# A change to a kernel

A Trainium2 kernel in raw Bass. Each change is traced through the code before it is run; then its result is given, and at the end why.

## The inputs

The reference program's inputs, by name, type and shape:

~~~text
x: float32 [32, 64, 256]
cond_1024: float32 [32, 256]
mask_BxS_ik0: int32 [32, 64]
L0_cond_norm_w: float32 [256]
L0_cond_scale_w: float32 [256, 256]
L0_cond_scale_b: float32 [256]
L0_cond_shift_w: float32 [256, 256]
L0_cond_shift_b: float32 [256]
L0_cond_qkv_w: float32 [768, 256]
L0_cond_proj_w: float32 [256, 256]
L0_cond_proj_b: float32 [256]
L0_cond_mlp_w1: float32 [2048, 256]
L0_cond_mlp_b1: float32 [2048]
L0_cond_mlp_w2: float32 [256, 1024]
L0_cond_mlp_b2: float32 [256]
~~~

## The kernel

This version passes the check below. Parts that the changes do not touch are left out, as marked.

~~~python
from contextlib import ExitStack
import concourse.bass as bass
from concourse import mybir
F32 = mybir.dt.float32
F32R = mybir.dt.float32r
I32 = mybir.dt.int32
ALU = mybir.AluOpType
ACT = mybir.ActivationFunctionType
AX_X = mybir.AxisListType.X
P = 128
BATCH, SEQ, C = 32, 64, 256
HEADS = 16
D = C // HEADS
F = 4 * C
TILES = 4
GTOK = TILES * P
GROUPS = BATCH * SEQ // GTOK
BT = P // SEQ
BG = TILES * BT
NT = GROUPS * TILES
CK = C // P
HC = HEADS // CK
FJ = F // P
PAIRS = HEADS // 2
ROWS = 4
R = P // ROWS
SCALE = float(D) ** -0.5
EPS = 1e-6
MASKED = -1.0e30
DOWN_LAG = 3
WCH = 1024
# ... lines 32 to 34 left out
W_COLS = W2_AT + FJ * C
W_STARTS = (0, WCH, *range(W1_AT, W_COLS, WCH))
W_ENDS = W_STARTS[1:] + (W_COLS,)
W_CHUNKS = len(W_STARTS)
SCALE_B, SHIFT_B, NORM_W, MLP_B1 = 0, CK, 2 * CK, 3 * CK
VEC_COLS = 3 * CK + 2 * FJ
def block_kernel(nc, x, cond_t, mask, weights, proj_w, mod_w, vecs, rows, out):
    x_v = x.rearrange("(g t p) c -> g p t c", g=GROUPS, t=TILES)
    out_v = out.rearrange("(n p) c -> n p c", p=P)
    with ExitStack() as ctx:
        def sb(name, shape, dt=F32):
            return ctx.enter_context(nc.sbuf_tensor(name, shape, dt))
        def ps(name, shape):
            return ctx.enter_context(nc.psum_tensor(name, shape, F32))
        def sem(name):
            return ctx.enter_context(nc.semaphore(name))
        w_hi = sb("w_hi", [P, W_COLS], F32R)
        w_lo = sb("w_lo", [P, W_COLS], F32R)
        w_raw = sb("w_raw", [P, 2, WCH])
        w_pr = sb("w_pr", [P, CK, C])
        vec = sb("vec", [P, VEC_COLS])
        proj_b = sb("proj_b", [P, C])
        mlp_b2 = sb("mlp_b2", [P, C])
        ident = sb("ident", [P, P])
        ident_r = sb("ident_r", [P, P], F32R)
        head_rows = sb("head_rows", [P, HC])
        head_eo = sb("head_eo", [P, 2])
        row_of = sb("row_of", [P, R])
        row_pair = sb("row_pair", [P, BT * CK])
        sel = sb("sel", [P, CK, BT, SEQ], F32R)
        neg_half = sb("neg_half", [P, TILES])
        cond = sb("cond", [P, CK, BATCH])
        scale_b1 = sb("scale_b1", [P, CK])
# ... lines 68 to 74 stand in the diff
        seq_scale = sb("seq_scale", [P, 1])
        exp_tab = sb("exp_tab", [P, 2, NT])
        x_in = sb("x_in", [P, TILES, C])
        x_nrm = sb("x_nrm", [P, TILES, C])
        x_res = sb("x_res", [P, TILES, C])
        x_ssq = sb("x_ssq", [P, TILES])
        x_pow = sb("x_pow", [P, TILES])
        x_inv = sb("x_inv", [P, TILES])
        x1 = sb("x1", [P, TILES, C])
# ... lines 84 to 93 left out
        by_head = sb("by_head", [P, CK, BG, 2, SEQ])
# ... lines 95 to 101 stand in the diff
        head_ones = sb("head_ones", [P, 2, D])
        ones_m = sb("ones_m", [P, 4, D])
        sum_inv = sb("sum_inv", [P, CK * P])
        o_t = sb("o_t", [P, CK, P])
        gate = sb("gate", [P, 2, GTOK])
# ... lines 107 to 109 left out
        gate_tanh = w_raw[:, :, 0:GTOK]
        p_t = w_raw[:, :, GTOK:2 * GTOK].rearrange("p f (j q) -> p f j q", q=P)
# ... lines 112 to 119 stand in the diff
        ps_m = ps("ps_m", [P, 2, 512])
        wqk = [w[:, QK_AT:V_AT].rearrange("p (k n) -> p k n", k=CK) for w in (w_hi, w_lo)]
# ... lines 122 to 129 left out
        ps_proj = ps_c[:, 0, 2 * P:2 * P + C]
        max_at = lambda n: ps_c[:, 1, 2 * P:3 * P] if n < 2 else ps_m[:, 0, 0:P]
# ... lines 132 to 152 stand in the diff
        st_done, first_exp_done = sem("st_done"), sem("first_exp_done")
        mask_tab_done, mask_tab_copied = sem("mask_tab_done"), sem("mask_tab_copied")
# ... lines 155 to 158 left out
        v_done, v_copied = sem("v_done"), sem("v_copied")
# ... lines 160 to 171 left out
        ps_m_read = sem("ps_m_read")
# ... lines 173 to 178 stand in the diff
        def v_bank(g, t):
            return (ps_m if is0(g) else ps_c)[:, t // 2, (t % 2) * C:(t % 2 + 1) * C]
        def k_bank(g, c):
            return ps_m[:, c, :] if g == 1 else ps_a[:, 2 + c, :]
# ... lines 183 to 216 stand in the diff
                for t in range(TILES):
                    n = TILES * g + t
                    sp.wait_ge(ps_m_read, n + 2)
                    dst = out_v[n] if isinstance(n, int) else out_v[bass.ds(n, 1)].rearrange("a p c -> (a p) c")
                    sp.dma_start(dst, y[:, t, :]).then_inc(y_free, 16)
# ... lines 222 to 228 left out
        def _(pe):
            def product(dst, lhs, rhs, lhs_at, rhs_at, n):
                for k in range(n):
                    for a, b in PARTS:
                        last = pe.matmul(dst, lhs[a][:, k, lhs_at], rhs[b][:, k, rhs_at],
# ... lines 234 to 242 stand in the diff
                for s in range(2):
                    for m in range(CK):
                        for k in range(CK):
                            last = pe.matmul(ps_m[:, s, m * BATCH:(m + 1) * BATCH],
                                             mod_sb[:, s, k, m * P:(m + 1) * P], cond[:, k, :],
# ... lines 248 to 273 stand in the diff
                for t in range(TILES):
                    pe.wait_ge(x_normed, TILES * g + t + 1)
                    for c in range(CK):
                        last = pe.transpose(bank[:, c, t * P:(t + 1) * P], x_nrm[:, t, c * P:(c + 1) * P], ident[:])
                        if t == TILES - 1:
                            last.then_inc(xt_done, 1)
            def k_proj(g, chunks=range(CK)):
# ... lines 281 to 286 stand in the diff
            def q_proj(g, chunks=range(CK)):
                pe.wait_ge(h1_scaled, CK * g + CK)
                if g == 1:
                    pe.wait_ge(first_exp_done, TILES)
                for c in chunks:
                    product(ps_a[:, c, :], wqk, h1, slice(c * P, (c + 1) * P), slice(0, GTOK), CK).then_inc(q_done, 1)
            def v_proj(g, tiles):
# ... lines 294 to 310 stand in the diff
                        s = r * R + BT * n + b
                        pe.matmul(ps_a[:, r, b * P:(b + 1) * P], ident_r[row_tile(r), s:s + 1].broadcast_to([R, P]),
                                  mask_row[row_tile(r), :].unsqueeze(1).broadcast_to([R, CK, SEQ]),
                                  start=(b == 0), stop=False)
                for c in range(CK):
                    for b in range(BT):
                        for r in range(ROWS):
                            at = slice(t * P + b * SEQ, t * P + (b + 1) * SEQ)
                            last = pe.matmul(ps_a[:, r, b * P + c * SEQ:b * P + (c + 1) * SEQ],
                                             by_head[row_tile(r), c, BT * t + b].rearrange("p h q -> p (h q)"),
                                             plain[row_tile(r), c, at], start=False,
                                             stop=(c == CK - 1 and b == BT - 1))
# ... lines 323 to 340 stand in the diff
                        for r in range(ROWS):
                            at = slice(t * P + b * SEQ, t * P + (b + 1) * SEQ)
# ... lines 343 to 345 left out
                                             start=False, stop=(c == CK - 1))
                last.then_inc(st_done, 1)
            def first_p_times_v(n):
# ... lines 349 to 355 stand in the diff
                    pe.wait_ge(x1_done, n)
# ... lines 357 to 425 left out
            def projection(g, t):
                n = TILES * g + t
                pe.wait_ge(o_done, n + 1)
                if is0(n):
                    pe.wait_ge(pr_loaded, 16)
                for k in range(CK):
                    last = pe.matmul(ps_proj, o_t[:, k, :], w_pr[:, k, :], start=(k == 0), stop=(k == CK - 1))
                last.then_inc(proj_done, 1)
# ... lines 434 to 493 left out
            def stage_x(g, m, more):
                lead = g == 1
                for t in range(TILES):
# ... lines 497 to 512 left out
                    if t == 3:
                        if m == 0:
                            wait_w_lo(pe, W_CHUNKS - 2)
                            wait_w_lo(pe, W_CHUNKS - 1)
                        mlp_down(m, 0, range(early(more)))
                    projection(g, t)
# ... lines 519 to 555 stand in the diff
                scores(1, 1)
# ... lines 557 to 576 left out
            pe.wait_ge(ident_ready, 2)
# ... lines 578 to 584 stand in the diff
            q_proj(0)
# ... lines 586 to 592 stand in the diff
                stage_y(g, g - 1, True)
# ... lines 594 to 598 left out
        def _(act):
            act.dma_start(cond[:], cond_t).then_inc(cond_loaded, 16)
            act.dma_start(mod_sb, mod_w).then_inc(mod_loaded, 16)
            act.wait_ge(consts_ready, 1)
            act.activation(table_warm[:], neg_half[:, 0:1], ACT.Exp)
# ... lines 604 to 619 stand in the diff
                act.wait_ge(x_squared, TILES * g + TILES)
                for t in tiles:
                    act.activation(x_nrm[:, t, :], x_in[:, t, :], ACT.Copy, scale=x_inv[:, t:t + 1])\
                        .then_inc(x_normed, 1)
            def h1_parts(g):
                if not is0(g):
                    act.wait_ge(v_done, TILES * g)
                for c in range(CK):
                    act.wait_ge(h1_full, CK * g + c + 1)
                    act.activation(h1_hi[:, c, :], h_full[:, c, :], ACT.Copy).then_inc(h1_hi_done, 1)
            def h2_parts(g, chunks=range(CK)):
                if not is0(g):
                    act.wait_ge(up_done, FJ * g)
# ... lines 633 to 649 stand in the diff
                    act.wait_ge(v_done, t // 2 * 2 + 2)
                    act.activation(v_m[:, t, :, 0:4:3, :], v_bank(0, t).rearrange("p (j h d) -> p j h d", j=PAIRS, h=2),
# ... lines 652 to 670 stand in the diff
                    for e in range(2):
                        act.activation(by_head[:, c, :, e, :], k_bank(g, c).rearrange("p (s k) -> p s k", k=SEQ), ACT.Copy,
                                       scale=head_eo[:, e:e + 1]).then_inc(k_copied, 1)
            def q_copy(g, chunks=range(CK)):
                for c in chunks:
                    act.wait_ge(q_done, CK * g + c + 1)
# ... lines 677 to 698 left out
            def x1_squares(g, t):
                n = TILES * g + t
                act.wait_ge(x1_done, n + 1)
                if not is0(g):
                    act.wait_ge(x1t_done, CK * g)
                act.activation(x1_nrm[:, t, :], x1[:, t, :], ACT.Square, scale=1.0 / 16.0,
                               accum_out=x1_ssq[:, t:t + 1]).then_inc(x1_squared, 1)
            def x1_norm(g, t):
                act.wait_ge(x1_inverted, TILES * g + t + 1)
                act.wait_ge(x1_squared, TILES * g + t + 1)
                act.activation(x1_nrm[:, t, :], x1[:, t, :], ACT.Copy, scale=x1_inv[:, t:t + 1])\
                    .then_inc(x1_normed, 1)
# ... lines 711 to 718 stand in the diff
                act.activation(gate[:, j % 2, :], bank[:, 0, :], ACT.Identity, bias=half_b1[:, j:j + 1], scale=0.5)\
                    .then_inc(gate_read, 1)
            def g_first(m, j):
                n = FJ * m + j
                act.wait_ge(g_done, n + 1)
                act.activation(g_hi[:, j, :], gate[:, j % 2, :], ACT.Copy).then_inc(g_hi_done, 1)
            def stage_x(g, m, more):
                lead = g == 1
                for t in range(TILES):
# ... lines 728 to 746 left out
                    if more and t == 1:
                        x_squares(g + 1)
# ... lines 749 to 781 stand in the diff
# ... lines 782 to 800 left out
            x_squares(0)
# ... lines 802 to 813 stand in the diff
# ... lines 814 to 824 left out
        def _(pool):
# ... lines 826 to 830 left out
            def x_power(g):
                if not is0(g):
                    pool.wait_ge(x_inverted, g)
# ... lines 834 to 844 stand in the diff
                pool.tensor_tensor(s_v, s_v, s_max[:, t % 2, :].unsqueeze(2).broadcast_to([P, HEADS, SEQ]),
                                   ALU.subtract).then_inc(max_subtracted, 1)
            def x1_power(g, t):
                n = TILES * g + t
                pool.wait_ge(x1_squared, n + 1)
                if not is0(g):
                    pool.wait_ge(x1_inverted, n - TILES + 1)
                pool.tensor_tensor(x1_pow[:, t:t + 1], x1_ssq[:, t:t + 1], neg_half[:, t:t + 1], ALU.pow)\
                    .then_inc(x1_powed, 1)
            def y_bias(g, t):
# ... lines 855 to 860 stand in the diff
                pool.tensor_tensor(g_lo[:, j, :], gate[:, j % 2, :], g_hi[:, j, :].bitcast(F32), ALU.subtract)\
                    .then_inc((g_lo_even, g_lo_odd)[j % 2], 1)
            def qk_split_lo(h, done):
                half = slice(h * C, (h + 1) * C)
                raw = w_raw[:, 0, :].rearrange("p (k n) -> p k n", k=CK)
                pool.tensor_tensor(wqk[1][:, :, half], raw[:, :, half], wqk[0][:, :, half].bitcast(F32), ALU.subtract)\
                    .then_inc(done, 1)
# ... lines 868 to 874 stand in the diff
# ... lines 875 to 883 left out
            def v_cleared(t):
# ... lines 885 to 904 stand in the diff
                x_bias(1)
            def stage_y(g, more):
                x1_power(g, TILES - 1)
                if more:
                    x_bias(g + 1)
# ... lines 910 to 926 stand in the diff
# ... lines 927 to 933 left out
        def _(dve):
# ... lines 935 to 939 left out
            def heads_and_rows():
# ... lines 941 to 952 left out
                dve.tensor_scalar(sel[:], row_pair[:].rearrange("p (b c) -> p c b", c=CK).unsqueeze(3)
                                  .broadcast_to([P, CK, BT, SEQ]), -1.0, None, ALU.mult).then_inc(consts_built, 1)
                dve.wait_ge(zeroed, 4)
                for hp in range(2):
                    dve.memset(head_ones[hp * SEQ:(hp + 1) * SEQ, hp, :], 1.0)
# ... lines 958 to 982 stand in the diff
                    dve.tensor_scalar(scale_w[:, m, :], ps_m[:, 0, m * BATCH:(m + 1) * BATCH], scale_b1[:, m:m + 1], 0.1,
                                      ALU.add, ALU.max).then_inc(mod_step, 1)
                dve.wait_ge(mod_step, CK + 2)
# ... lines 986 to 991 stand in the diff
                                             vec[:, SHIFT_B + m:SHIFT_B + m + 1], None, ALU.add)
                    last.then_inc(ps_m_read if m == CK - 1 else mod_step, 1)
                dve.wait_ge(ps_m_read, 1)
                dve.wait_ge(mod_step, 3 * CK + 1)
            def x_norms_first():
# ... lines 997 to 1003 stand in the diff
            seqs = lambda ap: ap.rearrange("p (b k) -> p b k", b=BG)
            def adaln_scaled(g, src, src_done, scaled):
                for c in range(CK):
                    dve.wait_ge(src_done, CK * g + c + 1)
                    dve.tensor_tensor(seqs(h_full[:, c, :]), seqs(src[:, c, :]), by_seq(scale_w, g, c), ALU.mult)\
                        .then_inc(scaled, 1)
            def adaln_shifted(g, scaled, full):
                for c in range(CK):
                    dve.wait_ge(scaled, CK * g + c + 1)
                    dve.tensor_tensor(seqs(h_full[:, c, :]), seqs(h_full[:, c, :]), by_seq(shift, g, c), ALU.add)\
                        .then_inc(full, 1)
# ... lines 1015 to 1022 left out
            def adaln1(g, bank=ps_a):
                if isinstance(g, int) and g < 2:
                    pass
                else:
                    dve.wait_ge(h2_lo_done, CK * (g - 1))
                adaln(g, bank, xt_done, h1_scaled, h1_full)
            def h1_second(g, chunks=range(CK)):
                adaln_second(g, h1_hi, h1_hi_done, h1_lo, h1_lo_done, chunks)
# ... lines 1031 to 1036 left out
            def first_scores_max(n):
                top = first_max[:, n % 2]
                dve.wait_ge(first_s_done, n + 1)
                if n > 1:
                    dve.wait_ge(max_split, n - 1)
                dve.tensor_reduce(top, ps_a[:, :, 0:2 * P].rearrange("p r (a k) -> p r a k", k=SEQ), AX_X, ALU.max)\
                    .then_inc(first_max_done, 1)
                dve.wait_ge(first_max_done, n + 1)
                if n > 0:
                    dve.wait_ge(maxt_done, n)
                dve.tensor_copy(m_hl[:, :, 0:BT * CK], top).then_inc(max_hi, 1)
                dve.wait_ge(max_hi, n + 1)
                dve.tensor_tensor(m_hl[:, :, BT * CK:2 * BT * CK], top, m_hl[:, :, 0:BT * CK].bitcast(F32),
                                  ALU.subtract).then_inc(max_split, 1)
# ... lines 1051 to 1093 left out
            def x_clamp(g):
                if not is0(g):
                    dve.wait_ge(x_normed, TILES * g)
                dve.wait_ge(x_powed, g + 1)
                dve.tensor_scalar(x_inv[:], x_pow[:], 1.0 / EPS, None, ALU.min).then_inc(x_inverted, 1)
            def x1_clamp(g, t):
                n = TILES * g + t
                if not is0(g):
                    dve.wait_ge(x1_normed, n - TILES + 1)
                dve.wait_ge(x1_powed, n + 1)
                dve.tensor_scalar(x1_inv[:, t:t + 1], x1_pow[:, t:t + 1], 1.0 / EPS, None, ALU.min)\
                    .then_inc(x1_inverted, 1)
# ... lines 1106 to 1126 left out
            def stage_x(g, m, more):
                lead = g == 1
                for t in range(TILES):
# ... lines 1130 to 1149 left out
                    if not lead:
# ... lines 1151 to 1173 stand in the diff
                x1_clamp(0, 3)
# ... lines 1175 to 1203 left out
            heads_and_rows()
# ... lines 1205 to 1217 stand in the diff
# ... lines 1218 to 1259 left out
~~~

## The check

Each version is built for the chip and then run in the instruction-level simulator with its race detector on. The run must end, and the outputs must be finite and agree with the reference within bounds. A version can fail by a data race, a semaphore race, a deadlock, NaN or inf, wrong values, a read of memory that it has not written, or a refusal by the build. The simulator fills memory that was never written with NaN and refuses most reads of bytes that still belong to an earlier tile.

## Change 1, to the kernel above

~~~diff
--- before.py
+++ after.py
@@ -68,7 +68,6 @@
         scale_w = sb("scale_w", [P, CK, BATCH])
         shift = sb("shift", [P, CK, BATCH])
         mask_raw = sb("mask_raw", [P, SEQ], I32)
-        mask_is = sb("mask_is", [P, SEQ])
         mask_row = sb("mask_row", [P, SEQ], F32R)
         mask_bias = sb("mask_bias", [P, SEQ])
         all_masked = sb("all_masked", [P, 1])
@@ -95,7 +94,7 @@
         plain = sb("plain", [P, CK, GTOK])
         s_max = sb("s_max", [P, 2, HEADS])
         m_hl = sb("m_hl", [P, ROWS, R], F32R)
-        m_t = sb("m_t", [P, P], F32R)
+        m_t = sb("m_t", [P, 2, P], F32R)
         s_sb = sb("s_sb", [P, 2, HEADS * SEQ])
         mask_add = sb("mask_add", [P, NT, SEQ])
         v_diag = sb("v_diag", [P, TILES, PAIRS, BT, 2, D])
@@ -112,8 +111,9 @@
         first_p = s_sb[:].rearrange("p i (r c h q) -> p i r c h q", r=ROWS, c=CK, h=2)
         v_m = v_diag[:].rearrange("p t j b h d -> p t j (b h) d")
         first_max = s_max[:].rearrange("p i (r j) -> p i r j", r=ROWS)
-        cond_tanh = y[:, 0, 0:CK * BATCH].rearrange("p (k b) -> p k b", k=CK)
-        table_warm = y[:, 1, 0:1]
+        cond_tanh = sum_inv[:, 0:CK * BATCH].rearrange("p (k b) -> p k b", k=CK)
+        table_warm = o_t[:, 0, 0:1]
+        raw_bufs = [w_raw[:, 0], w_raw[:, 1], gate[:].rearrange("p i n -> p (i n)"), y[:].rearrange("p t c -> p (t c)")]
         mod_sb = s_sb[:, 1, :].rearrange("p (s k n) -> p s k n", s=2, k=CK)
         ps_a = ps("ps_a", [P, ROWS, 512])
         ps_c = ps("ps_c", [P, 2, 512])
@@ -132,21 +132,23 @@
         ps_spt = ps_a[:].rearrange("p r (a w k) -> p (r a) w k", a=4, w=2)
         PARTS = ((0, 0), (0, 1), (1, 0))
         vec_loaded, rows_loaded, cond_loaded = sem("vec_loaded"), sem("rows_loaded"), sem("cond_loaded")
-        mask_loaded, mod_loaded = sem("mask_loaded"), sem("mod_loaded")
-        w_loaded = [sem("w_loaded_even"), sem("w_loaded_odd")]
+        mask_first_loaded, mask_loaded, mod_loaded = sem("mask_first_loaded"), sem("mask_loaded"), sem("mod_loaded")
+        w_loaded = [sem("w_loaded_0"), sem("w_loaded_1"), sem("w_loaded_2"), sem("w_loaded_3")]
         w_hi_done = sem("w_hi_done")
         wk_lo_done, w_lo_done = sem("wk_lo_done"), sem("w_lo_done")
         ident_ready, consts_ready = sem("ident_ready"), sem("consts_ready")
         consts_built, mask_step, mod_step = sem("consts_built"), sem("mask_step"), sem("mod_step")
+        mask_row_ready = sem("mask_row_ready")
         exp_tab_done, exp_tab_ready = sem("exp_tab_done"), sem("exp_tab_ready")
         cond_silu, mod_done, heads_ready = sem("cond_silu"), sem("mod_done"), sem("heads_ready")
         zeroed = sem("zeroed")
         half_b1_ready, cond_tanh_done = sem("half_b1_ready"), sem("cond_tanh_done")
-        x_loaded, x_squared, x_powed = sem("x_loaded"), sem("x_squared"), sem("x_powed")
+        x_first_loaded, x_loaded, x_squared, x_powed = sem("x_first_loaded"), sem("x_loaded"), sem("x_squared"), sem("x_powed")
         x_inverted, x_normed, x_biased = sem("x_inverted"), sem("x_normed"), sem("x_biased")
         xt_done, h1_scaled, h1_full = sem("xt_done"), sem("h1_scaled"), sem("h1_full")
         h1_hi_done, h1_lo_done = sem("h1_hi_done"), sem("h1_lo_done")
         k_done, k_copied, q_done, q_copied = sem("k_done"), sem("k_copied"), sem("q_done"), sem("q_copied")
+        q_last_copied = sem("q_last_copied")
         first_s_done, first_max_done = sem("first_s_done"), sem("first_max_done")
         max_hi, max_split = sem("max_hi"), sem("max_split")
         maxt_done, maxt_copied = sem("maxt_done"), sem("maxt_copied")
@@ -173,6 +175,13 @@
         y_free = sem("y_free")
         block = ctx.enter_context(nc.Block())
         is0 = lambda g: isinstance(g, int) and g == 0
+        def x_src(g):
+            return x1 if is0(g) else x_in
+        def wait_x(eng, g):
+            if is0(g):
+                eng.wait_ge(x_first_loaded, 16)
+            else:
+                eng.wait_ge(x_loaded, 16 * g)
         def wait_w_lo(eng, s):
             eng.wait_ge(w_lo_done, s + 1)
         last_banks = [ps_a[:, 2, 0:C], ps_a[:, 3, 0:C], ps_c[:, 0, 0:C], ps_c[:, 1, 0:C]]
@@ -183,34 +192,37 @@
         def k_count(g):
             return CK + 2 * CK * g
         def q_count(g):
-            return 2 * CK + CK * g
+            return 2 * CK - 1 + CK * g
         def row_tile(r):
             return slice(r * R, (r + 1) * R)
         @block.sync
         def _(sp):
             def load_x(g):
-                if not is0(g):
+                if is0(g):
+                    sp.dma_start(x1[:], x_v[0]).then_inc(x_first_loaded, 16)
+                    return
+                if g > 1:
                     sp.wait_ge(x_normed, TILES * g)
                     sp.wait_ge(x_biased, TILES * g)
-                src = x_v[g] if isinstance(g, int) else x_v[bass.ds(g, 1)].rearrange("a p t c -> (a p) t c")
-                sp.dma_start(x_in[:], src).then_inc(x_loaded, 16)
+                sp.dma_start(x_in[:], x_v[g]).then_inc(x_loaded, 16)
             def load_w(s):
-                if s >= 2:
-                    wait_w_lo(sp, s - 2)
+                if s >= 4:
+                    wait_w_lo(sp, s - 4)
                 at, end = W_STARTS[s], W_ENDS[s]
-                sp.dma_start(w_raw[:, s % 2, 0:end - at], weights[:, at:end]).then_inc(w_loaded[s % 2], 16)
+                sp.dma_start(raw_bufs[s % 4][:, 0:end - at], weights[:, at:end]).then_inc(w_loaded[s % 4], 16)
             load_x(0)
             sp.dma_start(vec[:], vecs).then_inc(vec_loaded, 16)
+            sp.dma_start(mask_raw[row_tile(0), :], mask).then_inc(mask_first_loaded, 16)
             load_w(0)
             load_w(1)
+            load_x(1)
+            load_w(2)
+            for r in range(1, ROWS):
+                sp.dma_start(mask_raw[row_tile(r), :], mask).then_inc(mask_loaded, 16)
             sp.dma_start(proj_b[:], rows[0:1, :].broadcast_to([P, C])).then_inc(rows_loaded, 16)
-            for r in range(ROWS):
-                sp.dma_start(mask_raw[row_tile(r), :], mask).then_inc(mask_loaded, 16)
+            load_w(3)
             sp.dma_start(mlp_b2[:], rows[1:2, :].broadcast_to([P, C])).then_inc(y_free, 16)
             sp.dma_start(w_pr[:], proj_w).then_inc(pr_loaded, 16)
-            for s in range(2, 4):
-                load_w(s)
-            load_x(1)
             for s in range(4, W_CHUNKS):
                 load_w(s)
             def store_y(g):
@@ -234,9 +246,9 @@
                                          start=(k == 0 and (a, b) == PARTS[0]),
                                          stop=(k == n - 1 and (a, b) == PARTS[-1]))
                 return last
-            def keep_warm(n, bank=ps_c):
+            def keep_warm(n, dst=ps_c[:, 1, 3 * P:4 * P]):
                 for _ in range(n):
-                    pe.matmul(bank[:, 1, 3 * P:4 * P], ident[:], ident[:], start=True, stop=True)
+                    pe.matmul(dst, ident[:], ident[:], start=True, stop=True)
             def modulation():
                 pe.wait_ge(cond_silu, 1)
                 pe.wait_ge(mod_loaded, 16)
@@ -248,26 +260,28 @@
                                              start=(k == 0), stop=(k == CK - 1))
                     last.then_inc(mod_done, 1)
             def exp_table():
-                pe.wait_ge(mask_step, 5)
+                pe.wait_ge(mask_step, 4)
+                pe.wait_ge(ps_m_read, 1)
                 for b in range(BT):
                     rows_ = slice(b * SEQ, (b + 1) * SEQ)
                     mine = ident[0:BATCH, 0:BATCH].rearrange("s (n b) -> s b n", b=BT)[:, b, :]
-                    pe.matmul(ps_c[rows_, 0, 0:NT], mask_bias[0:BATCH, :], mine, start=True, stop=True)
-                    last = pe.matmul(ps_c[rows_, 0, NT:2 * NT], seq_scale[0:BATCH, :].broadcast_to([BATCH, SEQ]), mine,
+                    pe.matmul(ps_m[rows_, 1, 0:NT], mask_bias[0:BATCH, :], mine, start=True, stop=True)
+                    last = pe.matmul(ps_m[rows_, 1, NT:2 * NT], seq_scale[0:BATCH, :].broadcast_to([BATCH, SEQ]), mine,
                                      start=True, stop=True)
                 last.then_inc(exp_tab_done, 1)
             def mask_table(i):
-                pe.wait_ge(v_copied, TILES)
+                pe.wait_ge(mask_step, 4)
                 for k in range(NT // 2):
                     for b in range(BT):
                         seq = BT * (i * (NT // 2) + k) + b
-                        last = pe.matmul(ps_m[b * SEQ:(b + 1) * SEQ, i, k * SEQ:(k + 1) * SEQ],
+                        last = pe.matmul(ps_c[b * SEQ:(b + 1) * SEQ, i, k * SEQ:(k + 1) * SEQ],
                                          ident[0:BATCH, seq:seq + 1].broadcast_to([BATCH, SEQ]),
                                          mask_bias[0:BATCH, :], start=True, stop=True)
                 last.then_inc(mask_tab_done, 1)
             def x_transposed(g, bank=ps_a):
                 if bank is ps_m:
-                    pe.wait_ge(maxt_copied, TILES)
+                    pe.wait_ge(v_copied, TILES)
+                    pe.wait_ge(exp_tab_ready, 1)
                 elif not is0(g):
                     pe.wait_ge(pt_first, TILES * (g - 1))
                     pe.wait_ge(pt_second, TILES * (g - 1))
@@ -281,6 +295,7 @@
                 pe.wait_ge(h1_lo_done, CK * g + CK)
                 if g == 1:
                     pe.wait_ge(h1_scaled, 2 * CK)
+                    pe.wait_ge(maxt_copied, TILES)
                 for c in chunks:
                     product(k_bank(g, c), wqk, h1, slice(C + c * P, C + (c + 1) * P), slice(0, GTOK), CK)\
                         .then_inc(k_done, 1)
@@ -294,17 +309,20 @@
                 for t in tiles:
                     if is0(g):
                         pe.wait_ge(ps_m_read, 1)
+                        if t >= 2:
+                            pe.wait_ge(exp_tab_ready, 1)
                     else:
                         pe.wait_ge(h2_scaled, CK * g)
                     product(v_bank(g, t), h1, wv, slice(t * P, (t + 1) * P), slice(0, C), CK).then_inc(v_done, 1)
             def first_scores(n):
                 if n == 0:
                     pe.wait_ge(q_copied, q_count(0))
+                    pe.wait_ge(q_last_copied, 1)
                     pe.wait_ge(k_copied, k_count(0))
                 else:
                     pe.wait_ge(first_max_done, n)
-                if n > 1:
-                    pe.wait_ge(first_exp_done, n - 1)
+                if n > 2:
+                    pe.wait_ge(first_exp_done, n - 2)
                 t = n
                 for b in range(BT):
                     for r in range(ROWS):
@@ -323,18 +341,22 @@
                 last.then_inc(first_s_done, 1)
             def max_transposed(n):
                 pe.wait_ge(max_split, n + 1)
-                if n == 2:
+                if n == 0:
                     pe.wait_ge(mask_tab_copied, 2)
+                elif n == 2:
+                    pe.wait_ge(h1_scaled, 2 * CK)
+                else:
+                    pe.wait_ge(maxt_copied, n)
                 pe.transpose(max_at(n), m_hl[:].bitcast(F32).rearrange("p r i -> p (r i)"), ident[:]).then_inc(maxt_done, 1)
             def scores_t(t):
                 pe.wait_ge(maxt_copied, t + 1)
                 pe.wait_ge(first_max_done, min(t + 2, TILES))
-                if t == TILES - 1:
+                if t > 0:
                     pe.wait_ge(first_exp_done, t)
                 for c in range(CK):
                     for r in range(ROWS):
                         pe.matmul(ps_a[:, r, 2 * P + c * P:2 * P + (c + 1) * P],
-                                  sel[row_tile(r), c].rearrange("p b k -> p (b k)"), m_t[row_tile(r), :],
+                                  sel[row_tile(r), c].rearrange("p b k -> p (b k)"), m_t[row_tile(r), t % 2, :],
                                   start=(c == 0), stop=False)
                 for c in range(CK):
                     for b in range(BT):
@@ -349,7 +371,7 @@
                 t = n
                 pe.wait_ge(first_exp_done, n + 1)
                 if n == 0:
-                    pe.wait_ge(exp_tab_ready, 1)
+                    pe.wait_ge(maxt_copied, 2)
                     pe.wait_ge(v_copied, TILES)
                 else:
                     pe.wait_ge(o_done, n)
@@ -519,37 +541,33 @@
             def first_group():
                 first_scores(0)
                 v_proj(0, (2, 3))
-                exp_table()
                 first_scores(1)
                 max_transposed(0)
-                mask_table(0)
+                x_transposed(1, ps_m)
                 scores_t(0)
+                max_transposed(1)
+                first_scores(2)
+                pe.wait_ge(maxt_copied, 2)
                 keep_warm(4)
-                first_scores(2)
-                max_transposed(1)
-                mask_table(1)
+                first_p_times_v(0)
                 scores_t(1)
-                first_p_times_v(0)
+                max_transposed(2)
                 first_scores(3)
-                max_transposed(2)
                 projection(0, 0)
+                first_p_times_v(1)
+                max_transposed(3)
                 scores_t(2)
-                max_transposed(3)
-                first_p_times_v(1)
-                x_transposed(1, ps_m)
+                projection(0, 1)
                 scores_t(3)
-                projection(0, 1)
                 first_p_times_v(2)
-                pe.wait_ge(first_exp_done, TILES)
-                keep_warm(5, ps_a)
+                k_proj(1, (0,))
                 projection(0, 2)
+                k_proj(1, (1,))
                 first_p_times_v(3)
-                k_proj(1, (0,))
+                q_proj(1, (0,))
                 projection(0, 3)
-                k_proj(1, (1,))
-                q_proj(1, (0,))
+                q_proj(1, (1,))
                 x1_transposed(0)
-                q_proj(1, (1,))
                 v_proj(1, range(TILES))
                 scores(1, 0)
                 mlp_gate(0, 0)
@@ -578,7 +596,12 @@
             keep_warm(10)
             modulation()
             x_transposed(0)
-            keep_warm(19)
+            keep_warm(6, ps_a[:, 3, 0:P])
+            mask_table(0)
+            keep_warm(4, ps_a[:, 3, 0:P])
+            mask_table(1)
+            exp_table()
+            keep_warm(5, ps_a[:, 3, 0:P])
             pe.wait_ge(wk_lo_done, 1)
             k_proj(0)
             wait_w_lo(pe, 0)
@@ -586,7 +609,7 @@
             wait_w_lo(pe, 1)
             v_proj(0, (0, 1))
             pe.wait_ge(consts_built, 4)
-            pe.wait_ge(mask_step, 3)
+            pe.wait_ge(mask_row_ready, 1)
             first_group()
             for g in range(1, GROUPS - 1):
                 stage_x(g, g - 1, True)
@@ -604,16 +627,16 @@
             act.wait_ge(cond_loaded, 16)
             act.activation(cond_tanh[:], cond[:], ACT.Tanh, scale=0.5).then_inc(cond_tanh_done, 1)
             def w_split_hi(s):
-                act.wait_ge(w_loaded[s % 2], 16 * (s // 2 + 1))
+                act.wait_ge(w_loaded[s % 4], 16 * (s // 4 + 1))
                 at, end = W_STARTS[s], W_ENDS[s]
-                act.activation(w_hi[:, at:end], w_raw[:, s % 2, 0:end - at], ACT.Copy).then_inc(w_hi_done, 1)
+                act.activation(w_hi[:, at:end], raw_bufs[s % 4][:, 0:end - at], ACT.Copy).then_inc(w_hi_done, 1)
             def x_squares(g, tiles=range(TILES)):
-                act.wait_ge(x_loaded, 16 * g + 16)
+                wait_x(act, g)
                 if not is0(g):
                     act.wait_ge(xt_done, CK * g)
                     act.wait_ge(x_inverted, g)
                 for t in tiles:
-                    act.activation(x_nrm[:, t, :], x_in[:, t, :], ACT.Square, scale=1.0 / 16.0,
+                    act.activation(x_nrm[:, t, :], x_src(g)[:, t, :], ACT.Square, scale=1.0 / 16.0,
                                    accum_out=x_ssq[:, t:t + 1]).then_inc(x_squared, 1)
             def x_norms(g, tiles=range(TILES)):
                 act.wait_ge(x_inverted, g + 1)
@@ -633,17 +656,12 @@
                 for c in chunks:
                     act.wait_ge(h2_full, CK * g + c + 1)
                     act.activation(h2_hi[:, c, :], h_full[:, c, :], ACT.Copy).then_inc(h2_hi_done, 1)
-            def first_k_copy():
-                for c in range(CK):
-                    act.wait_ge(k_done, c + 1)
-                    act.activation(plain[:, c, :], k_bank(0, c), ACT.Copy).then_inc(k_copied, 1)
             def first_q_copy():
                 act.wait_ge(heads_ready, 2)
-                for c in range(CK):
+                for c, e in ((0, 0), (0, 1), (1, 0)):
                     act.wait_ge(q_done, c + 1)
-                    for e in range(2):
-                        act.activation(by_head[:, c, :, e, :], ps_a[:, c, :].rearrange("p (s q) -> p s q", q=SEQ), ACT.Copy,
-                                       scale=head_eo[:, e:e + 1]).then_inc(q_copied, 1)
+                    act.activation(by_head[:, c, :, e, :], ps_a[:, c, :].rearrange("p (s q) -> p s q", q=SEQ), ACT.Copy,
+                                   scale=head_eo[:, e:e + 1]).then_inc(q_copied, 1)
             def first_v_copy():
                 act.wait_ge(zeroed, 2)
                 for t in range(TILES):
@@ -652,19 +670,16 @@
                                    ACT.Copy).then_inc(v_copied, 1)
             def max_copy(n):
                 act.wait_ge(maxt_done, n + 1)
-                act.activation(m_t[:], max_at(n), ACT.Copy).then_inc(maxt_copied, 1)
+                act.activation(m_t[:, n % 2, :], max_at(n), ACT.Copy).then_inc(maxt_copied, 1)
             def first_exps(n):
                 act.wait_ge(st_done, n + 1)
+                act.wait_ge(first_s_done, min(n + 3, TILES))
                 if n == 0:
                     act.wait_ge(exp_tab_ready, 1)
                 elif n >= 2:
                     act.wait_ge(pv_done, n - 1)
                 act.activation(first_p[:, n % 2].rearrange("p r c h q -> p r (c h q)"), ps_a[:, :, 2 * P:4 * P], ACT.Exp,
                                bias=exp_tab[:, 0, n:n + 1], scale=exp_tab[:, 1, n:n + 1]).then_inc(first_exp_done, 1)
-            def mask_copy(i):
-                act.wait_ge(mask_tab_done, i + 1)
-                act.activation(mask_add[:, i * (NT // 2):(i + 1) * (NT // 2), :],
-                               ps_m[:, i, :].rearrange("p (n k) -> p n k", k=SEQ), ACT.Copy).then_inc(mask_tab_copied, 1)
             def k_copy(g, chunks=range(CK)):
                 for c in chunks:
                     act.wait_ge(k_done, CK * g + c + 1)
@@ -711,8 +726,8 @@
             def gate_parts(m, j, bank=ps_m):
                 n = FJ * m + j
                 act.wait_ge(gate_done, n + 1)
-                if m == 0 and j < 2:
-                    wait_w_lo(act, W_CHUNKS - 2 + j)
+                if m == 0 and j == 0:
+                    wait_w_lo(act, W_CHUNKS - 1)
                 if j >= 2:
                     act.wait_ge((g_lo_even, g_lo_odd)[j % 2], FJ // 2 * m + j // 2)
                 act.activation(gate_tanh[:, j % 2, :], bank[:, 0, :], ACT.Tanh, bias=half_b1[:, j:j + 1], scale=0.5)
@@ -749,33 +764,29 @@
                     if b < FJ:
                         g_first(m, b)
             def first_group():
+                max_copy(0)
                 w_split_hi(4)
-                max_copy(0)
+                max_copy(1)
                 first_exps(0)
-                mask_copy(0)
+                h1_parts(1)
+                max_copy(2)
                 w_split_hi(5)
-                max_copy(1)
-                x_norms(1, (0, 1))
-                mask_copy(1)
                 first_exps(1)
-                x_norms(1, (2, 3))
+                max_copy(3)
+                x1_squares(0, 0)
+                first_exps(2)
                 w_split_hi(6)
-                max_copy(2)
-                first_exps(2)
-                max_copy(3)
+                first_exps(3)
+                x1_norm(0, 0)
+                x1_squares(0, 1)
                 w_split_hi(7)
-                x1_squares(0, 0)
-                first_exps(3)
-                h1_parts(1)
-                x1_squares(0, 1)
-                x1_norm(0, 0)
+                x1_norm(0, 1)
                 x1_squares(0, 2)
-                x1_norm(0, 1)
                 k_copy(1, (0,))
                 x1_norm(0, 2)
+                k_copy(1, (1,))
                 x1_squares(0, 3)
                 x1_norm(0, 3)
-                k_copy(1, (1,))
                 q_copy(1, (0,))
                 h2_parts(0, (0,))
                 q_copy(1, (1,))
@@ -802,12 +813,12 @@
             w_split_hi(0)
             w_split_hi(1)
             h1_parts(0)
+            x_squares(1)
             w_split_hi(2)
-            first_k_copy()
+            x_norms(1)
             first_q_copy()
             w_split_hi(3)
             first_v_copy()
-            x_squares(1)
             first_group()
             act.wait_ge(half_b1_ready, 1)
             for g in range(1, GROUPS - 1):
@@ -834,11 +845,11 @@
                 pool.wait_ge(x_squared, TILES * g + TILES)
                 pool.tensor_tensor(x_pow[:], x_ssq[:], neg_half[:], ALU.pow).then_inc(x_powed, 1)
             def x_bias(g):
-                pool.wait_ge(x_loaded, 16 * g + 16)
+                wait_x(pool, g)
                 if not is0(g):
                     pool.wait_ge(x1_done, TILES * g)
                 for t in range(TILES):
-                    pool.tensor_tensor(x_res[:, t, :], x_in[:, t, :], proj_b[:], ALU.add).then_inc(x_biased, 1)
+                    pool.tensor_tensor(x_res[:, t, :], x_src(g)[:, t, :], proj_b[:], ALU.add).then_inc(x_biased, 1)
             def subtract_max(g, t):
                 pool.wait_ge(max_done, TILES * (g - 1) + t + 1)
                 s_v = s_sb[:, t % 2, :].rearrange("p (h k) -> p h k", h=HEADS)
@@ -855,6 +866,8 @@
                 n = TILES * g + t
                 pool.wait_ge(x1_done, n + 1)
                 pool.wait_ge(y_free, 16 * TILES * g + 16)
+                if n == 0:
+                    wait_w_lo(pool, W_CHUNKS - 1)
                 pool.tensor_tensor(y[:, t, :], x1[:, t, :], mlp_b2[:], ALU.add).then_inc(y_biased, 1)
             def g_second(m, j):
                 pool.wait_ge(g_hi_done, FJ * m + j + 1)
@@ -868,7 +881,7 @@
             def w_split_lo(s):
                 pool.wait_ge(w_hi_done, s + 1)
                 cols = slice(W_STARTS[s], W_ENDS[s])
-                raw = w_raw[:, s % 2, 0:W_ENDS[s] - W_STARTS[s]]
+                raw = raw_bufs[s % 4][:, 0:W_ENDS[s] - W_STARTS[s]]
                 pool.tensor_tensor(w_lo[:, cols], raw, w_hi[:, cols].bitcast(F32), ALU.subtract)\
                     .then_inc(w_lo_done, 1)
             def stage_x(g, m, more):
@@ -885,20 +898,21 @@
                 pool.wait_ge(pv_done, t + 1)
                 pool.memset(v_diag[:, t], 0.0).then_inc(vdiag_zeroed, 1)
             def first_group():
-                x_power(1)
-                pool.wait_ge(max_split, 2)
+                pool.wait_ge(max_split, 1)
+                w_split_lo(3)
+                pool.wait_ge(max_split, 3)
                 w_split_lo(4)
-                pool.wait_ge(max_split, 3)
+                pool.wait_ge(max_split, 4)
                 w_split_lo(5)
+                x1_power(0, 0)
+                pool.wait_ge(h1_lo_done, 2 * CK)
+                w_split_lo(6)
+                x1_power(0, 1)
+                w_split_lo(7)
                 v_cleared(0)
-                pool.wait_ge(max_split, 4)
-                w_split_lo(6)
-                x1_power(0, 0)
                 v_cleared(1)
-                w_split_lo(7)
-                x1_power(0, 1)
+                x1_power(0, 2)
                 v_cleared(2)
-                x1_power(0, 2)
                 x1_power(0, 3)
                 v_cleared(3)
                 subtract_max(1, 0)
@@ -910,17 +924,16 @@
                     subtract_max(g + 1, 0)
             pool.wait_ge(consts_ready, 1)
             x_power(0)
-            pool.wait_ge(ps_m_read, 1)
+            pool.wait_ge(mod_step, 2 * CK + 2)
             pool.wait_ge(w_hi_done, 1)
             qk_split_lo(1, wk_lo_done)
             pool.wait_ge(h1_lo_done, CK)
             qk_split_lo(0, w_lo_done)
+            x_power(1)
             w_split_lo(1)
             w_split_lo(2)
             pool.wait_ge(rows_loaded, 16)
             x_bias(0)
-            pool.wait_ge(max_split, 1)
-            w_split_lo(3)
             first_group()
             for g in range(1, GROUPS - 1):
                 stage_x(g, g - 1, True)
@@ -958,25 +971,43 @@
                     last = dve.memset(ones_m[:, 3 * hp, :], 1.0)
                 last.then_inc(consts_built, 1)
             def masks():
-                dve.wait_ge(mask_loaded, 16 * ROWS)
-                dve.tensor_scalar(mask_is[:], mask_raw[:], 0, None, ALU.is_equal).then_inc(mask_step, 1)
+                mine = row_tile(0)
+                dve.wait_ge(mask_first_loaded, 16)
+                dve.tensor_scalar(mask_bias[mine, :], mask_raw[mine, :], 0, None, ALU.is_equal).then_inc(mask_step, 1)
                 dve.wait_ge(mask_step, 1)
-                dve.tensor_reduce(all_masked[:], mask_is[:], AX_X, ALU.min).then_inc(mask_step, 1)
-                dve.tensor_scalar(mask_row[:], mask_is[:], MASKED, None, ALU.mult).then_inc(mask_step, 1)
-                dve.wait_ge(mask_step, 3)
-                dve.tensor_scalar(seq_scale[:], all_masked[:], -SCALE, SCALE, ALU.mult, ALU.add).then_inc(mask_step, 1)
-                dve.tensor_scalar(mask_bias[:], mask_is[:], all_masked[:, 0:1], MASKED, ALU.subtract, ALU.mult)\
+                dve.tensor_reduce(all_masked[mine, :], mask_bias[mine, :], AX_X, ALU.min).then_inc(mask_step, 1)
+                dve.wait_ge(mask_step, 2)
+                dve.tensor_scalar(seq_scale[mine, :], all_masked[mine, :], -SCALE, SCALE, ALU.mult, ALU.add)\
                     .then_inc(mask_step, 1)
+                dve.tensor_scalar(mask_bias[mine, :], mask_bias[mine, :], all_masked[mine, 0:1], MASKED, ALU.subtract,
+                                  ALU.mult).then_inc(mask_step, 1)
+            def mask_rows():
+                dve.wait_ge(mask_first_loaded, 16)
+                dve.wait_ge(mask_loaded, 16 * (ROWS - 1))
+                dve.tensor_scalar(mask_row[:], mask_raw[:], 0, MASKED, ALU.is_equal, ALU.mult).then_inc(mask_row_ready, 1)
+            def mask_copy(i):
+                dve.wait_ge(mask_tab_done, i + 1)
+                dve.tensor_copy(mask_add[:, i * (NT // 2):(i + 1) * (NT // 2), :],
+                                ps_c[:, i, :].rearrange("p (n k) -> p n k", k=SEQ)).then_inc(mask_tab_copied, 1)
+            def first_k_copy():
+                for c in range(CK):
+                    dve.wait_ge(k_done, c + 1)
+                    dve.tensor_copy(plain[:, c, :], k_bank(0, c)).then_inc(k_copied, 1)
+            def first_q_copy():
+                dve.wait_ge(heads_ready, 2)
+                dve.wait_ge(q_done, 2)
+                dve.tensor_scalar(by_head[:, 1, :, 1, :], ps_a[:, 1, :].rearrange("p (s q) -> p s q", q=SEQ),
+                                  head_eo[:, 1:2], None, ALU.mult).then_inc(q_last_copied, 1)
             def exp_table():
                 dve.wait_ge(exp_tab_done, 1)
-                dve.tensor_copy(exp_tab[:].rearrange("p w n -> p (w n)"), ps_c[:, 0, 0:2 * NT]).then_inc(exp_tab_ready, 1)
+                dve.tensor_copy(exp_tab[:].rearrange("p w n -> p (w n)"), ps_m[:, 1, 0:2 * NT]).then_inc(exp_tab_ready, 1)
             def cond_silu_():
                 dve.wait_ge(cond_tanh_done, 1)
                 dve.scalar_tensor_tensor(out=cond[:], in0=cond_tanh[:], scalar=1.0, in1=cond[:], op0=ALU.add,
                                          op1=ALU.mult).then_inc(mod_step, 1)
                 dve.wait_ge(mod_step, 1)
                 dve.tensor_scalar(cond[:], cond[:], 0.5, None, ALU.mult).then_inc(cond_silu, 1)
-            def modulation():
+            def modulation_scale():
                 dve.wait_ge(mod_step, 2)
                 dve.wait_ge(mod_done, 1)
                 for m in range(CK):
@@ -986,6 +1017,8 @@
                 for m in range(CK):
                     dve.tensor_scalar(scale_w[:, m, :], scale_w[:, m, :], 10.0, vec[:, NORM_W + m:NORM_W + m + 1],
                                       ALU.min, ALU.mult).then_inc(mod_step, 1)
+                dve.wait_ge(mod_step, 2 * CK + 2)
+            def modulation_shift():
                 dve.wait_ge(mod_done, 2)
                 for m in range(CK):
                     last = dve.tensor_scalar(shift[:, m, :], ps_m[:, 1, m * BATCH:(m + 1) * BATCH],
@@ -997,7 +1030,7 @@
                 dve.wait_ge(x_inverted, 1)
                 dve.wait_ge(x_squared, TILES)
                 for t in range(TILES):
-                    dve.tensor_scalar(x_nrm[:, t, :], x_in[:, t, :], x_inv[:, t:t + 1], None, ALU.mult)\
+                    dve.tensor_scalar(x_nrm[:, t, :], x1[:, t, :], x_inv[:, t:t + 1], None, ALU.mult)\
                         .then_inc(x_normed, 1)
             def by_seq(table, g, c):
                 return table[:, c, bass.ds(BG * g, BG)].unsqueeze(2).broadcast_to([P, BG, SEQ])
@@ -1151,23 +1184,20 @@
                         g_second(m, 2 * t)
             def first_group():
                 first_scores_max(0)
-                exp_table()
                 first_scores_max(1)
-                x_clamp(1)
+                adaln_scaled(1, ps_m, xt_done, h1_scaled)
+                adaln_shifted(1, h1_scaled, h1_full)
                 first_scores_max(2)
                 first_normalise_o(0)
                 first_scores_max(3)
                 x1_add(0, 0)
                 first_normalise_o(1)
-                adaln_scaled(1, ps_m, xt_done, h1_scaled)
+                x1_clamp(0, 0)
                 x1_add(0, 1)
-                adaln_shifted(1, h1_scaled, h1_full)
+                h1_second(1)
                 first_normalise_o(2)
-                x1_clamp(0, 0)
-                h1_second(1, (0,))
+                x1_clamp(0, 1)
                 x1_add(0, 2)
-                h1_second(1, (1,))
-                x1_clamp(0, 1)
                 first_normalise_o(3)
                 x1_clamp(0, 2)
                 x1_add(0, 3)
@@ -1205,13 +1235,22 @@
             cond_silu_()
             dve.wait_ge(vec_loaded, 16)
             dve.tensor_scalar(scale_b1[:], vec[:, SCALE_B:SCALE_B + CK], 1.0, None, ALU.add).then_inc(mod_step, 1)
+            masks()
             x_clamp(0)
             x_norms_first()
-            modulation()
-            adaln1(0)
+            modulation_scale()
+            adaln_scaled(0, ps_a, xt_done, h1_scaled)
+            modulation_shift()
+            adaln_shifted(0, h1_scaled, h1_full)
             h1_second(0)
-            masks()
+            exp_table()
+            mask_copy(0)
+            mask_copy(1)
+            mask_rows()
+            x_clamp(1)
             dve.tensor_scalar(half_b1[:], vec[:, MLP_B1:MLP_B1 + FJ], 0.5, None, ALU.mult).then_inc(half_b1_ready, 1)
+            first_k_copy()
+            first_q_copy()
             first_group()
             for g in range(1, GROUPS - 1):
                 stage_x(g, g - 1, True)
~~~

### Trace

1. Hunks in order:
- `mask_is` goes. `m_t` becomes `[P, 2, P]`. `cond_tanh` and `table_warm` move from `y` to `sum_inv` and `o_t`.
- `raw_bufs` adds `gate` and `y` as weight landing buffers.
- Semaphores are added: four `w_loaded`, `mask_first_loaded`, `x_first_loaded`, `mask_row_ready`, `q_last_copied`.
- Group 0 of x lands in `x1`, and `x_loaded` starts at group 1. `q_count` becomes 3 + 2g.
- SP loads are reordered, with a lag of four.
- PE: `keep_warm` takes a dst, the exp table moves to `ps_m` bank 1, the mask table moves to `ps_c`, the waits of scores and max change, and `first_group` is reordered.
- Act: loses the K copy, the mask copy and one Q copy, and is reordered.
- Pool: waits and order change.
- DVE: takes over those copies, builds masks on rows 0:32, and splits modulation.

2. Do four landing buffers hold a chunk? The split indices 0 to 7 name eight chunks of at most 1024 columns. `gate` has 2·512 = 1024 and `y` 4·256 = 1024. Chunks 0 and 4 use `w_raw[:, 0]`, 1 and 5 `w_raw[:, 1]`, 2 and 6 `gate`, 3 and 7 `y`. `load_w(4)` waits `w_lo_done` >= 1, which follows `w_hi_done` >= 1, so both readers are done; `load_w(7)` waits for 4. The waits on `w_loaded[s % 4]` are 16 and then 32, and the second DMA on a semaphore is issued only after the first was consumed.

3. Can `gate` or `y` be overwritten while chunk 6 or 7 sits there? `gate_parts` at m = 0, j = 0 waits `w_lo_done` >= 8 before it writes `gate`. `y_bias` at n = 0 has `wait_w_lo(pool, W_CHUNKS - 1)`, also 8. Old scratch in `y` is gone. `cond_tanh` takes 64 of the 256 columns of `sum_inv`, is read by DVE in `cond_silu_` and is finished by `mod_step` 1. `table_warm` lies in `o_t`, first written for real after several Act semaphores have passed to DVE.

4. x for group 0 in `x1`: the readers are Act squares, DVE norms and Pool `x_bias(0)`. `x1_add` is left out, so its wait on `x_biased` is not visible; DVE has itself waited `x_squared` >= 4. For x of group 1, `x_loaded` >= 16 matches one load. `load_x(2)` waits `x_normed` and `x_biased` >= 8, so `x_in` is free.

5. Startup on DVE. `mod_step` runs 1, 2, then 4 (clamp), 6 (scale), 7 (first shift), with the last shift on `ps_m_read`. `adaln_scaled(0)` runs after 6, `adaln_shifted(0)` after `ps_m_read` 1 and `mod_step` 7. `masks` counts 1, 2, 3, 4, and PE waits 4. Only rows 0:32 of `mask_bias` and `seq_scale` are written, and PE reads `[0:BATCH]`, the same 32. `mask_row` is written whole after 16 + 48.

6. PSUM at startup. `mask_table` fills `ps_c` banks 0 and 1 (8·64 = 512 columns). After `x_transposed(0)` the startup `keep_warm` calls now go to `ps_a` bank 3, away from banks 0 and 1 that DVE reads. The exp table in `ps_m` bank 1 waits `ps_m_read` 1, and `v_proj` for t >= 2 waits `exp_tab_ready`. `max_transposed(0)` waits `mask_tab_copied` 2 before touching `ps_c` bank 1. `x_transposed(1, ps_m)` waits `v_copied` 4 and `exp_tab_ready`.

7. Does the early x for group 1 lock? Act `x_norms(1)` needs `x_inverted` 2. DVE reaches `x_clamp(1)` after the exp and mask copies, which need PE items placed before `k_proj(0)`. Pool `x_power(1)` needs `x_squared` 8, from Act `x_squares(1)`, and follows `qk_split_lo(0)`, whose `h1_lo_done` 2 comes from DVE before `exp_table`. No cycle there. `w_split_hi(2)` precedes the norms, so Pool's chunk 2 goes through.

8. Counts after the copy split: `q_copied` gets 3 from Act and `q_last_copied` 1 from DVE; `first_scores(0)` waits both. `k_copied` gets 2 from DVE, then 4 per group, as in `k_count`.

9. PE writes against readers in `ps_a`. `first_scores(2)` waits `first_max_done` 2; `first_exps(0)` waits `first_s_done` 3, so it cannot read during that write. `scores_t(1)` waits `first_max_done` 3 and `first_exp_done` 1. `first_scores(3)` waits max 3 and exp 1; `first_exps(1)` waits `first_s_done` 4. `scores_t(2)` waits max 4 and exp 2, `scores_t(3)` exp 3. No PE write meets a reader.

10. What about two readers? `first_scores_max(2)` on DVE and `first_exps(0)` on Act both start from `first_s_done` 3 and read columns 0:256 and 256:512 of the same banks. The DVE Q copy and the Act copy of `c == 1, e == 0` both read `ps_a` bank 1. The Trainium skill's PSUM page says a ScalarE read with a VectorE read on one bank and quadrant collides on the chip. No byte is written by either, and the check runs in a simulator; whether its detector counts two reads is not shown. This stays open as the main risk.

11. `m_t` slots. Act `max_copy(2)` rewrites slot 0 after `first_exps(0)`, which waited `st_done` 1. `max_copy(3)` follows `first_exps(1)`, `st_done` 2. `max_at(0)` and `max_at(1)` share columns; `max_transposed(1)` waits `maxt_copied` 1. `max_transposed(2)` writes `ps_m` bank 0 after `h1_scaled` 4, and `max_transposed(3)` waits `maxt_copied` 3. `k_proj(1)` waits `maxt_copied` 4. The default `keep_warm(4)` in `ps_c` bank 1 comes after `maxt_copied` 2.

12. Deadlock walk of `first_group`. PE reaches `first_scores(2)` needing max 2 and `maxt_copied` 1. Act's exp 0 follows, then `h1_parts(1)` on `h1_full` 4, given by DVE after max 1. PE passes `first_p_times_v(0)`, `scores_t(1)`, `max_transposed(2)`, `first_scores(3)`. DVE then gives max 3 and `x1_add(0, 0)`; Act gives exp 1. `x1_clamp(0, 0)` needs Pool after chunk 5, whose high split precedes exp 1. `scores_t(3)` needs exp 3 in count, given by `first_exps(2)`. Pool's chunk 6 waits `h1_lo_done` 4, and DVE does `h1_second(1)` without chunk 6.

13. The tail: Act `w_split_hi(7)` precedes `x1_norm(0, 1)`, and Pool `w_split_lo(7)` comes after `x1_power(0, 1)`, so `x1_clamp(0, 1)` is served. `k_copy(1, (1,))` needs `k_proj(1, (1,))`, which PE issues after `projection(0, 2)`, served by `first_normalise_o(2)`. `x1_squares(0, 3)` needs `projection(0, 3)`, after `q_proj(1, (0,))` with `first_exp_done` 4. The order closes.

14. `h1_parts(1)` overwrites `h1_hi` after `v_done` 4. SBUF grows by 512 − 256 = 256 bytes, a small step. DVE's Q copy has one PSUM tensor and a `[P, 1]` SBUF scalar, legal.

15. Weighing: every printed wait closes. The riskiest new accesses are `gate` and `y` as landing buffers, closed by the `W_CHUNKS - 1` waits. The shared bank reads of step 10 are a place where a bank conflict could be reported. The forecast is a pass, with a race as the runner-up.

Verdict before the run: it passes the check (chance of passing: 73 in 100).

### Result

The version failed with a data race.

~~~text
PsumBankConflict: PSUM bank conflict (core 0): Activation READ(ps_a) and the earlier DVE READ(ps_a) both use PSUM bank 1, partitions 0-31, and nothing orders them: the earlier instruction is DVE instruction #47 and engine Activation is only synchronized with DVE instructions through #43.
Prior Instruction I-3458 : DVE TensorScalarPtr wait:S[q_done]>=2 out=[dt.float32@by_head_set+1088:[[2048, 128], [128, 8], [1, 64]]] in=[dt.float32@ps_a_set+512:[[2048, 128], [1, 512]], dt.float32@head_eo_set+1:[[2, 128], [1, 1]]] op0=AluOpType.mult reverse0=False op1=AluOpType.bypass reverse1=False apply_transpose=False is_tensor_scalar_addr=False is_scalar_tensor_tensor=False is_tensor_tensor_scan=False negate_second_output=False  update:S[q_last_copied]++1
Current Instruction I-2623 : ACT Activation wait:S[q_done]>=2 out=[dt.float32@by_head_set+1024:[[2048, 128], [128, 8], [1, 64]]] in=[dt.float32@ps_a_set+512:[[2048, 128], [1, 512]], 0, dt.float32@head_eo_set:[[2, 128], [1, 1]], 0] func=ActivationFunctionType.Copy  update:S[q_copied]++1
~~~

## Trying a fix

Step 10 found it: I-3458 is the `q_last_copied` copy, DVE #47; I-2623 is Act's `c == 1, e == 0` copy, ordered only through DVE #43. Both wait `q_done` >= 2. DVE needs `q_copied` 3; step 10's other pair needs `first_exps` behind `first_max_done`.

~~~diff
--- before.py
+++ after.py
@@ -674,5 +674,5 @@
             def first_exps(n):
                 act.wait_ge(st_done, n + 1)
-                act.wait_ge(first_s_done, min(n + 3, TILES))
+                act.wait_ge(first_max_done, min(n + 3, TILES))
                 if n == 0:
                     act.wait_ge(exp_tab_ready, 1)
@@ -997,4 +997,5 @@
                 dve.wait_ge(heads_ready, 2)
                 dve.wait_ge(q_done, 2)
+                dve.wait_ge(q_copied, q_count(0))
                 dve.tensor_scalar(by_head[:, 1, :, 1, :], ps_a[:, 1, :].rearrange("p (s q) -> p s q", q=SEQ),
                                   head_eo[:, 1:2], None, ALU.mult).then_inc(q_last_copied, 1)
~~~

Act's three Q copies need nothing after DVE's Q copy, so `q_copied` 3 arrives. Exp 0 now follows max 2, and exp 1 follows max 3; `first_scores(3)` still waits exp 1 in count, so max 3 follows exp 0. Neither max needs the exp that now waits for it, so no cycle appears. The remaining risk is a second conflict that the first hid, likely in left-out bank users; a pass is still favoured. Chance of passing: 77 in 100.

The patched version passed the check.

The pass confirms the two waits together; no run tested either hunk alone, and the patched version was not run on a chip. The patch cures the fault by real order: it gives up the overlap of the bank 1 copies, of exp 0 with max 2 and of exp 1 with max 3. "needs" is too strong in both places: Act could instead wait `q_last_copied`, or the maxes `first_exp_done`; neither was run. That max 3 does not need exp 1 rests in part on `first_normalise_o(0)`, which stands ahead of it in DVE's queue and whose body is left out; the pass shows that no cycle arose.

## Why change 1 failed

The deciding rule is in the message and in the Trainium skill's PSUM page: two engines may not use one bank and quadrant at once, reads against reads included. In the passing kernel Act made all four Q copies on its own queue.

A run on a chip would be harmed where the reads overlap: for such reads the page reports `PSUM_COLLISION` and mostly wrong data. Whether these two overlap in time on a chip was not tested.

The trace in hindsight. Step 10 found the exact pair and called it the main risk, but left it undecided: "No byte is written by either" and "whether its detector counts two reads is not shown". The check counts a PSUM bank conflict as a race, and the PSUM page includes two reads, so the pair should have decided the verdict. Step 15's "every printed wait closes" speaks of progress, not of the order between these two reads. That step wrongly calls the `gate` and `y` buffers the riskiest new accesses, and it forecasts a pass with the pair of step 10 still unordered.

Step 10's other pair is also real by the code. `first_exps(0)` and `first_scores_max(2)` both become free to read all four banks after `first_s_done` 3; likewise `first_exps(1)` and `first_scores_max(3)` after 4. Formerly `first_scores(2)` waited for `first_exp_done` 1, which kept exp 0 ahead of max 2. The patched version turns that order round: each of these exps waits for its max. The message does not name these pairs, and no run left them alone unordered, so a report on them is likely, not run.

The recounts of semaphores in steps 5, 8 and 11 hold.

To carry over. When two engines use the same 32-partition quadrant of one PSUM bank, look for waits that order them, directly or through another engine, even if both only read; disjoint outputs or columns do not separate them.
